# A change to a kernel

A Trainium2 kernel in raw Bass. Each change is traced through the code before it is run; then its result is given, and at the end why.

## The inputs

From the reference program:

~~~python
kernel_name = 'mk_sandwich_d2_jaxref_r4_246f1c'
~~~

The reference program's inputs, by name, type and shape:

~~~text
L0_attn_x: float32 [8, 1024, 256]
L0_attn_W_dq: float32 [256, 64]
L0_attn_W_uq: float32 [64, 256]
L0_attn_W_dkv: float32 [256, 64]
L0_attn_W_uk: float32 [64, 256]
L0_attn_W_uv: float32 [64, 256]
L0_attn_W_o: float32 [256, 256]
L0_ffn_fast_b: float32 [16, 16]
L0_ffn_w_fc: float32 [1024, 256]
L0_ffn_w_proj: float32 [256, 1024]
L0_ffn_u: float32 [1024, 16]
L0_ffn_v: float32 [16, 256]
L0_ffn_gate: float32 []
L1_attn_Wq: float32 [256, 256]
L1_attn_Wk: float32 [256, 256]
L1_attn_Wv: float32 [256, 256]
L1_attn_Wo: float32 [256, 256]
L1_attn_gamma: float32 [16]
L1_attn_beta: float32 [16]
L1_ffn_weight: float32 [256, 256]
L1_ffn_ln_gamma: float32 [256]
L1_ffn_ln_beta: float32 [256]
~~~

## The kernel

This version passes the check below. Parts that the changes do not touch are left out, as marked.

~~~python
from contextlib import ExitStack
import concourse.bass as bass
from concourse import mybir
F32 = mybir.dt.float32
BF16 = mybir.dt.bfloat16
ALU = mybir.AluOpType
ACT = mybir.ActivationFunctionType
AX = mybir.AxisListType
P = 128
EPS = 1e-5
EPS_IN = 1e-3
NEG = -3.0e38
PARTS = 3
Q_SLOT = (1, 2, 0)
K_SLOT = (1, 0, 2)
STACK = 16 * 6
MAIN = 16 * 4
TOP = 16 * 7
class Sizes:
    def __init__(self, x, w_dq, w_fc):
        self.B, self.S, self.D = x.shape
        self.C = w_dq.shape[1]
        self.HID = w_fc.shape[0]
        self.DK = 16
        self.H = self.D // self.DK
        self.DC = self.D // P
        self.HC = self.HID // P
        self.TILES = self.B * self.S // P
        self.G = 4
        self.GT = self.G * P
        self.HPU = 4
        self.UPB = self.H // self.HPU
        self.UNITS = self.B * self.UPB
        self.ST = self.S // P
        assert self.S == 2 * self.GT and 2 * self.C == P and self.DC == 2 and self.H * self.DK == self.D
def build(nc, a, out):
    z = Sizes(a["L0_attn_x"], a["L0_attn_W_dq"], a["L0_ffn_w_fc"])
    with ExitStack() as ctx:
        m = Resident(nc, ctx, z)
        def run(one_pass, *args, **settings):
# ... lines 41 to 52 stand in the diff
class Resident:
    def __init__(self, nc, ctx, z):
        def sb(name, shape, dt=F32):
            return ctx.enter_context(nc.sbuf_tensor(name, shape, dt))
        self.x = sb("x", [P, z.TILES, z.D])
# ... lines 58 to 82 left out
        self.qk_dram = nc.dram_tensor("qk_parts", [PARTS, 2, z.B * z.D, z.S], BF16, kind="Internal").ap()
        self.v_dram = nc.dram_tensor("values", [z.UNITS, P, z.ST, P], F32, kind="Internal").ap()
        self.sums_dram = nc.dram_tensor("sums", [z.B * z.H * 32, z.S], F32, kind="Internal").ap()
        self.inv_dram = nc.dram_tensor("reciprocals", [z.B * z.H, z.S], F32, kind="Internal").ap()
def sems(nc, *names):
    return [nc.alloc_semaphore(n) for n in names]
def wait_alone(eng, sem, value, alone):
    eng.wait_ge(sem, value)
    eng.sem_inc(alone, 1)
def statistics(m, dve, tiles, raw, mv, raw_done, mv_ready, n):
    for t, tile in enumerate(tiles):
        last = dve.bn_stats(raw[:, t, :], tile)
# ... lines 95 to 97 left out
        last = dve.bn_aggr(mv[:, t, :], raw[:, t, :])
# ... lines 99 to 106 left out
def normalise(dve, out, tiles, mv, rs):
    for t, tile in enumerate(tiles):
        last = dve.tensor_scalar(out[:, t, :], tile, mv[:, t, 0:1], rs[:, t:t + 1], ALU.subtract, ALU.mult)
    return last
def turn_group(pe, z, banks, src, ident):
    for c in range(z.DC):
        for t in range(z.G):
            last = pe.transpose(banks[c][:, t * P:(t + 1) * P], src[:, t, c * P:(c + 1) * P], ident[:, :])
    return last
def staggered(eng, groups, ahead, behind, behind_first=False):
    for u in range(2):
        ahead(0, u)
    with eng.Fori(0, groups // 2 - 1) as i:
# ... lines 120 to 125 left out
    for u in range(2):
        behind(groups // 2 - 1, u)
def lagged(eng, groups, *stages):
    rounds, most = groups // 2, max(lag for lag, _ in stages)
# ... lines 130 to 136 left out
    with eng.Fori(most, rounds) as i:
# ... lines 138 to 140 left out
def streamed(eng, groups, *stages):
    most = max(lag for lag, _ in stages)
    def step(i, u, exists):
# ... lines 144 to 148 left out
    for n in range(2 * head):
        step(n // 2, n % 2, lambda lag: lag <= n)
    with eng.Fori(head, groups // 2) as i:
        for u in range(2):
            step(i, u, lambda lag: True)
    for n in range(groups, groups + most):
        step(n // 2, n % 2, lambda lag: n - lag < groups)
def of_group(z, x, n):
    return [x[:, bass.ds(n * z.G + t, 1), :] for t in range(z.G)]
def weights_pass(nc, z, m, a):
    with ExitStack() as ctx:
        def sb(name, shape, dt=F32):
            return ctx.enter_context(nc.sbuf_tensor(name, shape, dt))
# ... lines 162 to 177 left out
        half = sb("half", [P, z.HC + z.DC + 1])
# ... lines 179 to 186 left out
        (loaded, x_loaded, ident_zero, ident_ready, zeros_ready, step, pe_step, drained, total_ready, total_in) = sems(
# ... lines 188 to 202 left out
        for row in range(0, P, z.HPU * z.DK):
            for column, name in ((m.gamma_col, "L1_attn_gamma"), (m.beta_col, "L1_attn_beta")):
                src = a[name].unsqueeze(1).unsqueeze(2).to_broadcast([z.DK, z.HPU, 1])
                loads.append((column[row:row + z.HPU * z.DK, :], src))
        for c in range(z.DC):
            for column, name in ((m.ln_gamma_col, "L1_ffn_ln_gamma"), (m.ln_beta_col, "L1_ffn_ln_beta")):
                loads.append((column[:, c:c + 1], a[name].unsqueeze(1)[c * P:(c + 1) * P, :]))
        @block.sync
        def _(sp):
            for dst, src in loads:
                sp.dma_start(dst, src).then_inc(loaded, 16)
            for b in range(z.B):
                sp.dma_start(m.x[:, b * z.ST:(b + 1) * z.ST, :], a["L0_attn_x"][b].rearrange("(n p) d -> p n d", p=P)
# ... lines 216 to 218 left out
        def _(pool):
# ... lines 220 to 222 left out
            for t in (m.ident, m.ident16):
                pool.affine_select(out=t[:, :], in_=t[:, :], compare_op=ALU.not_equal, fill=1.0, base=0,
                                   pattern=[[-1, P]], channel_multiplier=1).then_inc(ident_ready, 1)
            pool.wait_ge(total_in, 1)
            pool.partition_all_reduce(total[:, :], sums[:, z.HC + z.DC:], P,
                                      bass.bass_isa.ReduceOp.add).then_inc(total_ready, 1)
# ... lines 229 to 231 left out
        def _(dve):
            count = [0]
            def did(ins, name=None):
                count[0] += 1
                ins.then_inc(step, 1)
                dve.wait_ge(step, count[0])
# ... lines 238 to 246 left out
            dve.wait_ge(loaded, 16 * len(loads))
            for dst, rows in ((m.w_uq, slice(0, z.C)), (m.w_uk, slice(z.C, P))):
                did(dve.tensor_copy(dst[rows, :].rearrange("p (n d h) -> p n h d", d=z.DK, h=z.HPU),
                                    uq[rows, :].rearrange("p (n h d) -> p n h d", d=z.DK, h=z.HPU)))
# ... lines 251 to 256 left out
            did(dve.tensor_scalar(half[:, 0:z.HC + z.DC], scale[:, :], 0.5, None, ALU.mult))
            did(dve.tensor_scalar(nhalf[:, 0:z.HC + z.DC], scale[:, :], -0.5, None, ALU.mult))
            for name, w, dst, rows, width, at in ((T_FC, fc, fc_w, z.HC, z.D, 0),
                                                  (T_PROJ, proj, proj_w, z.DC, z.HID, z.HC)):
                view = neg[:, :].rearrange("p (r w) -> p r w", r=rows)
                for r in range(rows):
                    k = at + r
                    by = scale[:, k:k + 1] if name == T_FC else 1.0
                    dve.tensor_scalar(dst[:, r, :], w[:, r, :], half[:, k:k + 1], by, ALU.is_gt, ALU.mult)
                    last = dve.tensor_scalar(view[:, r, :], w[:, r, :], nhalf[:, k:k + 1], by, ALU.is_lt, ALU.mult)
                did(last)
                did(dve.tensor_tensor(dst[:, :, :], dst[:, :, :], view, ALU.subtract), name)
# ... lines 269 to 275 left out
            did(dve.tensor_scalar(half[:, k:k + 1], m.w_mean[:, :], 1e-5, 0.5, ALU.add, ALU.mult))
            did(dve.tensor_scalar(nhalf[:, k:k + 1], half[:, k:k + 1], -1.0, None, ALU.mult))
            did(dve.tensor_scalar(neg[:, 0:z.DC * z.D], ter[:, :, :].rearrange("p c n -> p (c n)"),
                                  nhalf[:, k:k + 1], None, ALU.is_lt))
            did(dve.scalar_tensor_tensor(out=m.w_ter[:, :, :].rearrange("p c n -> p (c n)"),
                                         in0=ter[:, :, :].rearrange("p c n -> p (c n)"), scalar=half[:, k:k + 1],
# ... lines 282 to 294 left out
            for n, (c, k) in enumerate((c, k) for c in range(z.DC) for k in range(z.HID // 512)):
                dst = m.w_fc[:, c, k * 512:(k + 1) * 512]
                take(None, lambda: dve.tensor_copy(dst, m.bank[4][:, :]))
                take("fc", lambda: dve.tensor_tensor(dst, dst, m.bank[5][:, :], ALU.add))
# ... lines 299 to 302 left out
            for w in range(4):
                dst = m.w_qkv[:, :, w * z.D:(w + 1) * z.D] if w < 3 else m.wo1[:, :, :]
                take("qkv", lambda: dve.tensor_copy(dst, m.bank[w][:, :].rearrange("p (c n) -> p c n", c=z.DC)))
            for c in range(z.DC):
                view = m.w_qkv[:, c, 0:2 * z.D].rearrange("p (h f) -> p h f", f=z.DK)
                mean = means[:, c * 2 * z.H:(c + 1) * 2 * z.H]
                did(dve.tensor_reduce(mean, view, AX.X, ALU.add))
                did(dve.tensor_scalar(mean, mean, 1.0 / z.DK, None, ALU.mult))
                did(dve.tensor_tensor(view, view, mean.unsqueeze(2).to_broadcast([P, 2 * z.H, z.DK]), ALU.subtract))
        @block.tensor
        def _(pe):
            pe.wait_ge(loaded, 16 * len(loads))
# ... lines 315 to 323 left out
            pe.wait_ge(step, dve_done[T_PROJ])
            done = pe_done["u_t"]
            for c in range(z.DC):
                for k in range(z.HID // 512):
# ... lines 328 to 333 left out
                    done += 2
                    pe.wait_ge(drained, done)
            for g in range(z.HC // 2):
                if g >= 2:
                    pe.wait_ge(drained, done + g - 1)
# ... lines 339 to 344 left out
            pe.wait_ge(step, dve_done["diag"])
# ... lines 346 to 348 left out
            for w in range(4):
                src = qkv[:, w, :, :] if w < 3 else wo[:, :, :]
                for c in range(z.DC):
                    for o in range(z.DC):
# ... lines 353 to 359 stand in the diff
            return [ctx.enter_context(nc.sbuf_tensor(f"l_{name}{u}", shape, dt)) for u in range(2)]
        raw, mv, sd, rs = sb("raw", [P, G, 6]), sb("mv", [P, G, 2]), sb("sd", [P, G]), sb("rs", [P, G])
        xn, xt, ct = sb("xn", [P, G, z.D]), sb("xt", [P, DC, z.GT]), sb("ct", [P, z.GT])
        parts, rest = sb("parts", [P, PARTS, 4, z.GT], BF16), sb("rest", [P, 4, z.GT])
        vx = sb("vx", [P, G, z.H, 32])
        stored = sems(nc, "l_stored0", "l_stored1")
        (raw_done, mv_ready, sd_ready, rs_ready, xn_ready, turned, xt_ready, c_ready, ct_ready, qk_ready,
         high_done, rest_done, mid_done, low_done, v_ready, vx_ready, ones_ready) = sems(
            nc, "l_raw_done", "l_mv_ready", "l_sd_ready", "l_rs_ready", "l_xn_ready", "l_turned", "l_xt_ready",
            "l_c_ready", "l_ct_ready", "l_qk_ready", "l_high_done", "l_rest_done", "l_mid_done", "l_low_done",
# ... lines 370 to 376 stand in the diff
                sp.sem_inc(stored[u], STORED)
            def store(i, u):
                n = 2 * i + u
                sp.wait_ge(vx_ready, 2 * n + 3)
                for t in range(G):
                    sp.dma_start(m.v_dram[bass.ts(i, z.UPB), :, u * G + t, :].rearrange("g p k -> p g k"),
# ... lines 383 to 391 stand in the diff
        def _(dve):
            for u in range(2):
                last = dve.memset(vx[u][:, :, :, 16:32], 1.0)
            last.then_inc(ones_ready, 1)
# ... lines 396 to 403 left out
            def split(i, u):
                n = 2 * i + u
                dve.wait_ge(low_done, n + 1)
                for j in range(4):
                    dve.wait_ge(high_done, 4 * n + j + 1)
                    dve.tensor_tensor(rest[u][:, j, :], m.bank[QK0 + j][:, :], parts[u][:, 0, j, :],
                                      ALU.subtract).then_inc(rest_done, 1)
                    dve.wait_ge(rest_done, 4 * n + j + 5)
                    dve.tensor_copy(parts[u][:, 1, j, :], rest[u][:, j, :]).then_inc(mid_done, 1)
# ... lines 413 to 418 stand in the diff
                    n = 2 * i + u
                    for j in range(4):
                        wait_alone(pool, mid_done, 4 * n + j + 1, m.alone)
                        last = pool.tensor_tensor(parts[u][:, 2, j, :], rest[u][:, j, :], parts[u][:, 1, j, :],
# ... lines 423 to 425 left out
        def _(act):
# ... lines 427 to 443 left out
            def take_heads(i, u):
                n = 2 * i + u
                act.wait_ge(stored[u], STORED * i + STORED)
                for j in range(4):
                    act.wait_ge(qk_ready, 4 * n + j + 1)
                    act.activation(parts[u][:, 0, j, :], m.bank[QK0 + j][:, :], ACT.Copy).then_inc(high_done, 1)
# ... lines 450 to 458 left out
            with act.Fori(0, GROUPS // 2 - 1) as i:
# ... lines 460 to 468 left out
        def _(pe):
# ... lines 470 to 484 left out
            def heads(i, u):
# ... lines 486 to 492 left out
            def values(i, u, k):
                n = 2 * i + u
                pe.wait_ge(vx_ready, 2 * n + k + 1)
                for t in range(2):
                    cols = slice((2 * k + t) * P, (2 * k + t + 1) * P)
# ... lines 498 to 502 left out
            with pe.Fori(0, GROUPS // 2 - 1) as i:
                for u in range(2):
                    down(i, u)
                    heads(i, u)
                    values(i, u, 0)
                    turn(i + 1, u)
                    values(i, u, 1)
            for u in range(2):
                down(GROUPS // 2 - 1, u)
                heads(GROUPS // 2 - 1, u)
                for k in range(2):
# ... lines 514 to 524 stand in the diff
    ROUNDS = (UNITS - 2) // RING
    assert UNITS == RING * ROUNDS + 2
    ROWS = STACK + 2 if softmax else STACK
    steps = [(h, kt) for h in range(2) for kt in range(4 * (h + 1))]
    STEPS = len(steps)
    DIAG = [s for s, (h, kt) in enumerate(steps) if kt >= 4 * h]
    AHEAD = 2
    PAIRS = 2 if softmax else 3
    SLOTS = 4
    chunks = [(hd, pieces) for hd in range(HPU // 2) for pieces in (
# ... lines 535 to 538 left out
    CH = 2 * CP
    assert CH == 3 * STEPS
    SRING = 3
    EARLY = 9
    with ExitStack() as ctx:
        def sb(name, shape, dt=F32, n=1):
# ... lines 545 to 552 stand in the diff
        stored = sm("stored0", "stored1")
        st_ready, p_ready, masked, pv_done, o_taken = sm("st_ready", "p_ready", "masked", "pv_done", "o_taken")
        LOADED = 16 * 15
        STORED = 16
        SB, OB = 4, (7 if softmax else 6, 7)
        OT = len(set(OB))
        PV, PR, STK, DR = SLOTS, PAIRS, SRING, 2
        if softmax:
            bias, = sb("bias", [P, 512])
            dump = sb("dump", [P, 512], BF16, SRING)
            peak, = sb("peak", [P, HPU * ST, 2])
            npeak, = sb("npeak", [P, HPU * ST])
            split, = sb("split", [P, 2, HPU * ST], BF16)
            rows, = sb("rows", [P, 2, HPU * ST], BF16)
            rows_loaded = sm(*[f"rows_loaded{r}" for r in range(RING)])
            (bias_zero, bias_ready, peak_set, s_ready, s_taken, npeak_ready, high_ready, split_ready,
             rows_ready) = sm("bias_zero", "bias_ready", "peak_set", "s_ready", "s_taken", "npeak_ready",
                              "high_ready", "split_ready", "rows_ready")
            ROWS_LOADED = 16 * 8
# ... lines 572 to 578 stand in the diff
                return slice(0, TOP + 2)
            return slice(0, STACK) if hd < HPU // 2 else slice(0, TOP)
        def q0(s):
            h, kt = steps[s]
            return max(0, kt * P - h * 512)
        def score_bank(s, hd):
            return 2 * ((2 * s + hd // 2) % PAIRS) + hd % 2
        def all_units(eng, unit):
            with eng.Fori(0, ROUNDS) as i:
                for r in range(RING):
                    unit(RING * i + r, r, i, True, True)
            unit(UNITS - 2, 0, ROUNDS, True, False)
            unit(UNITS - 1, 1, ROUNDS, False, False)
        @block.sync
        def _(sp):
            for u in range(2):
# ... lines 595 to 620 stand in the diff
                    at = qs[r][TOP + k:TOP + k + 1, :, :].rearrange("o h (q b i) -> o (h q) b i", b=4, i=32)
                    for b in range(4):
                        sp.dma_start(at[:, :, b, :], rows[32 * b:32 * b + 32, k, :]).then_inc(rows_loaded[r], 16)
            def store(n, h):
                sp.wait_ge(o_taken, 2 * n + h + 1 + OT)
                sp.dma_start(m.sums_dram[bass.ts(n, P), h * 512:(h + 1) * 512], osb[h][:, :]).then_inc(stored[h], 16)
            def unit(n, r, rnd, ahead, far):
                if far:
                    sp.wait_ge(pv_done, STEPS * n + PV)
                    load(n + 2, (r + 2) % RING)
                store(n, 0)
# ... lines 632 to 638 stand in the diff
            all_units(sp, unit)
            for h in range(2):
                sp.wait_ge(stored[h], STORED * (UNITS + 1))
        @block.gpsimd
        def _(pool):
            if softmax:
                pool.memset(bias[:, :], 0.0).then_inc(bias_zero, 1)
# ... lines 646 to 651 stand in the diff
                        pool.wait_ge(d_ready, STEPS * n + s + 1 + DR)
                    wait_alone(pool, p_ready, 2 * STEPS * n + 2 * s + 2 + PR, m.alone)
                    diag = p[s % SLOTS][:, :, q0(s):q0(s) + P]
                    pool.affine_select(out=diag, in_=diag, compare_op=ALU.is_ge, fill=0.0, base=0,
                                       pattern=[[0, HPU], [1, P]], channel_multiplier=-1).then_inc(masked, 1)
            all_units(pool, unit)
        @block.scalar
# ... lines 659 to 664 stand in the diff
                act.activation(osb[h][:, :], m.bank[OB[h]], ACT.Copy).then_inc(o_taken, 1)
            def weights(n, s):
                act.wait_ge(pv_done, STEPS * n + s + 1)
                for k in range(2):
                    act.wait_ge(st_ready, 2 * STEPS * n + 2 * s + k + 1)
                    heads = 2 if softmax or k == 0 else 1
                    at = score_bank(s, 2 * k)
                    act.activation(p[s % SLOTS][:, 2 * k:2 * k + heads, q0(s):512], m.psum[:, at:at + heads, q0(s):512],
                                   ACT.Exp if softmax else ACT.Square, scale=z.DK ** -0.5).then_inc(p_ready, 1)
# ... lines 674 to 679 left out
                    if s == 3:
                        take_sums(n, 0)
                take_sums(n, 1)
            for s in range(AHEAD):
                weights(0, s)
# ... lines 685 to 695 stand in the diff
                    for s in range(STEPS):
                        dve.wait_ge(st_ready, 2 * STEPS * n + 2 * s + 2)
                        bank = m.bank[score_bank(s, 3)][:, q0(s):512]
                        dve.tensor_copy(twin[s % 2][:, q0(s):512], bank).then_inc(twin_ready, 1)
                        dve.wait_ge(pv_done, STEPS * n + s + 1)
                        dve.wait_ge(twin_ready, STEPS * n + s + 1)
                        dve.scalar_tensor_tensor(out=p[s % SLOTS][:, 3, q0(s):512], in0=bank, scalar=1.0 / z.DK,
# ... lines 703 to 709 left out
            dve.wait_ge(bias_ready, 1)
            def maxima(n, a, b):
                for c in range(2 * a, 2 * b):
                    hd, pieces = chunks[c // 2][0] + c % 2 * HPU // 2, chunks[c // 2][1]
                    wait_alone(dve, s_ready, CH * n + c + 1, m.alone)
                    for qt, h, at, w in pieces:
                        piece, dst = m.bank[SB + c % SRING][:, at:at + w], peak[:, hd * ST + qt, h:h + 1]
                        if h < qt // 4:
                            last = dve.tensor_reduce(dst, piece, AX.X, ALU.max)
                        else:
                            last = dve.tensor_tensor_reduce(dump[c % SRING][:, at:at + w], piece, bias[:, 512 - w:], 1.0,
                                                            NEG, ALU.add, ALU.max, dst)
                    last.then_inc(s_taken, 1)
            def largest(n, before):
# ... lines 724 to 732 left out
                dve.transpose(rows[:, :, :].rearrange("p k c -> p (k c)"), split[:, :, :].rearrange("p k c -> p (k c)")
# ... lines 734 to 739 left out
                    maxima(n + 2, 0, EARLY)
            maxima(0, 0, CP)
            largest(0, None)
            maxima(1, 0, EARLY)
            all_units(dve, unit)
# ... lines 745 to 751 stand in the diff
                    pe.wait_ge(s_taken, CH * n + c + 1)
                    for qt, h, at, w in pieces:
                        last = pe.matmul(m.bank[SB + c % SRING][:, at:at + w], qs[r][0:TOP, hd, qt * P:(qt + 1) * P],
                                         ks[r][0:TOP, hd, h * 512:h * 512 + w], start=True, stop=True)
                    last.then_inc(s_ready, 1)
            def scores(n, r, s, k):
                h, kt = steps[s]
                pe.wait_ge(p_ready, 2 * STEPS * n + 2 * s + k + 1)
                if not softmax and k == 0:
                    pe.wait_ge(d_ready, STEPS * n + s + 1)
                for hd in (2 * k, 2 * k + 1):
                    live = operand_rows(hd)
                    last = pe.matmul(m.bank[score_bank(s, hd)][:, q0(s):512], ks[r][live, hd, kt * P:(kt + 1) * P],
                                     qs[r][live, hd, h * 512 + q0(s):(h + 1) * 512], start=True, stop=True)
                last.then_inc(st_ready, 1)
            def weigh(n, r, s):
                h, kt = steps[s]
                pe.wait_ge(p_ready, 2 * STEPS * n + 2 * s + 2 + PR)
                if not softmax:
# ... lines 771 to 775 left out
                for hd in range(HPU):
                    last = pe.matmul(m.bank[OB[h]][32 * hd:32 * hd + 32, q0(s):512], vs[r][:, kt, 32 * hd:32 * hd + 32],
# ... lines 778 to 780 left out
            def operands(n, r, rnd):
                pe.wait_ge(loaded[r], LOADED * rnd + LOADED)
                if softmax:
                    pe.wait_ge(rows_loaded[r], ROWS_LOADED * rnd + ROWS_LOADED)
            def unit(n, r, rnd, ahead, far):
                def some_maxima(k):
                    if not softmax:
                        return
                    half = CH // 2
                    if k < half and ahead:
                        maximum_scores(n + 1, (r + 1) % RING, half + k, half + k + 1)
                    if k >= half and far:
                        if k == half:
                            pe.wait_ge(loaded[(r + 2) % RING], LOADED * (rnd + (r + 2) // RING) + LOADED)
                        maximum_scores(n + 2, (r + 2) % RING, k - half, k - half + 1)
                for s in range(STEPS):
                    t = s + AHEAD
                    there = t < STEPS or ahead
                    if t == STEPS and ahead:
                        operands(n + 1, (r + 1) % RING, rnd + (r + 1) // RING)
                    at = (n, r, t) if t < STEPS else (n + 1, (r + 1) % RING, t - STEPS)
# ... lines 802 to 809 left out
            if softmax:
                pe.wait_ge(loaded[0], LOADED)
                maximum_scores(0, 0, 0, CH)
                pe.wait_ge(loaded[1], LOADED)
# ... lines 814 to 819 left out
def mix_pass(nc, z, m, wo, den_eps, flipped=None):
    tag = "m0" if den_eps is None else "m1"
    G, DC, GROUPS = z.G, z.DC, z.TILES // z.G
    with ExitStack() as ctx:
        def sb(name, shape, dt=F32):
            return [ctx.enter_context(nc.sbuf_tensor(f"{tag}_{name}{u}", shape, dt)) for u in range(2)]
        num, inv, att = sb("num", [P, DC, z.GT]), sb("inv", [P, DC, z.GT]), sb("att", [P, DC, z.GT])
        dens = ctx.enter_context(nc.sbuf_tensor(f"{tag}_dens", [P, z.B, P], F32))
        raw, mv, sd, rs = sb("raw", [P, G, 6]), sb("mv", [P, G, 2]), sb("sd", [P, G]), sb("rs", [P, G])
        moved = sb("moved", [P, G])
        loaded = sems(nc, f"{tag}_loaded0", f"{tag}_loaded1")
        inv_stored = sems(nc, f"{tag}_inv_stored0", f"{tag}_inv_stored1")
        (dens_loaded, padded, inverted, att_ready, y_ready, raw_done, mv_ready, sd_ready, rs_ready,
         moved_ready, shift_ready, added) = sems(nc, *[f"{tag}_{x}" for x in (
             "dens_loaded", "padded", "inverted", "att_ready", "y_ready", "raw_done", "mv_ready",
             "sd_ready", "rs_ready", "moved_ready", "shift_ready", "added")])
        if flipped is not None:
            raw2, mv2, sd2, rs2 = sb("raw2", [P, G, 6]), sb("mv2", [P, G, 2]), sb("sd2", [P, G]), sb("rs2", [P, G])
            offset, xn = sb("offset", [P, G]), sb("xn", [P, G, z.D])
            (raw2_done, mv2_ready, sd2_ready, rs2_ready, offset_ready, xn_ready, turned, flipped_ready) = sems(
# ... lines 840 to 842 left out
        HPC = P // z.DK
        LOADED = 16 * 2 * DC
# ... lines 845 to 849 left out
        def _(sp):
            heads = m.sums_dram.rearrange("(h k) t -> h k t", k=32)
            for b in range(z.B):
                src = heads[z.H * b:z.H * (b + 1), z.DK, :].rearrange("h (s t) -> h s t", t=P)
                sp.dma_start(dens[:, b, :], src).then_inc(dens_loaded, 16)
            def store(b, e):
                sp.wait_ge(inverted, b + 1)
                sp.dma_start(m.inv_dram[bass.ts(b, z.H), :].rearrange("h (s t) -> (h s) t", t=P),
                             dens[:, bass.ds(b, 1), :]).then_inc(inv_stored[e], 16)
            def load(i, u):
                sp.wait_ge(att_ready, 2 * i + u + 1)
                for c in range(DC):
                    src = heads[bass.ds(z.H * i + HPC * c, HPC), 0:z.DK, u * z.GT:(u + 1) * z.GT]
                    sp.dma_start(num[u][:, c, :], src).then_inc(loaded[u], 16)
                    rows = m.inv_dram[bass.ds(z.H * i + HPC * c, HPC), u * z.GT:(u + 1) * z.GT]
                    sp.dma_start(inv[u][:, c, :], rows.unsqueeze(1).to_broadcast([HPC, z.DK, z.GT])
                                 ).then_inc(loaded[u], 16)
            def batch(k, e, more):
                sp.wait_ge(inv_stored[e], 16 * k + 16)
                for u in range(2):
                    load(2 * k + e, u)
                if more:
                    store(2 * k + e + 2, e)
            for e in range(2):
                store(e, e)
            with sp.Fori(0, z.B // 2 - 1) as k:
# ... lines 876 to 880 left out
        def _(dve):
# ... lines 882 to 892 left out
            def add(i, u):
# ... lines 894 to 901 left out
                shift = m.shift[:, bass.ts(n, G)]
# ... lines 903 to 913 left out
            def largest(i, u):
                n = 2 * i + u
                dve.wait_ge(flipped_ready, n + 3)
                dve.tensor_reduce(m.peaks[:, bass.ds(n, 1)], flipped[:, bass.ds(n, 1), :, :].rearrange("p n c t -> p (n c) t"),
# ... lines 918 to 923 left out
        def _(pool):
            pool.sem_inc(att_ready, 2)
            def divide(i, u):
                n = 2 * i + u
                pool.wait_ge(y_ready, n + 1)
                pool.wait_ge(loaded[u], LOADED * i + LOADED)
                pool.sem_inc(m.alone, 1)
                pool.tensor_tensor(att[u][:, :, :], num[u][:, :, :], inv[u][:, :, :], ALU.mult).then_inc(att_ready, 1)
            with pool.Fori(0, GROUPS // 2) as i:
# ... lines 933 to 935 left out
        def _(act):
# ... lines 937 to 943 left out
            def inner(i, u):
# ... lines 945 to 947 left out
                for t, tile in enumerate(of_group(z, m.x, n)):
# ... lines 949 to 951 left out
            def take_turned(i, u):
                n = 2 * i + u
                act.wait_ge(turned, n + 3)
                for c in range(DC):
                    last = act.activation(flipped[:, bass.ds(n, 1), c, :].rearrange("p n t -> p (n t)"),
# ... lines 957 to 964 left out
        def _(pe):
# ... lines 966 to 968 left out
            def project(i, u):
# ... lines 970 to 972 left out
                for t, bank in enumerate(banks(u)):
# ... lines 974 to 993 left out
def add_group(pool, z, m, zt, zt_ready, added, i, u, credit):
    n = 2 * i + u
    wait_alone(pool, zt_ready, n + 1 + credit, m.alone)
    x = m.x[:, bass.ts(n, z.G), :]
    pool.tensor_tensor(x, x, zt[u][:, :, :], ALU.add).then_inc(added, 1)
def mlp_pass(nc, z, m):
    G, DC, HC, GROUPS = z.G, z.DC, z.HC, z.TILES // z.G
    with ExitStack() as ctx:
        def sb(name, shape, dt=F32, n=2):
            return [ctx.enter_context(nc.sbuf_tensor(f"f_{name}{u}", shape, dt)) for u in range(n)]
        raw, mv, sd, rs = sb("raw", [P, G, 6]), sb("mv", [P, G, 2]), sb("sd", [P, G]), sb("rs", [P, G])
        raw2, mv2, sd2, rs2 = sb("raw2", [P, G, 6]), sb("mv2", [P, G, 2]), sb("sd2", [P, G]), sb("rs2", [P, G])
        xn, xt, zt = sb("xn", [P, G, z.D]), sb("xt", [P, DC, z.GT]), sb("zt", [P, G, z.D])
        hid, sq, rest = sb("hid", [P, z.GT], n=2), sb("sq", [P, z.GT], n=2), sb("rest", [P, z.GT], n=4)
        parts = sb("parts", [P, PARTS, HC, z.GT], BF16)
        scaled = ctx.enter_context(nc.sbuf_tensor("f_scaled", [P, G, z.D], F32))
        (raw_done, mv_ready, sd_ready, rs_ready, xn_ready, turned, xt_ready, fc_ready, relu_ready, squared,
         rest_ready, mid_ready, low_ready, y_ready, scaled_ready,
         raw2_done, mv2_ready, sd2_ready, rs2_ready, zt_ready, added) = sems(nc, *["f_" + x for x in (
# ... lines 1013 to 1018 left out
        def _(dve):
# ... lines 1020 to 1030 left out
            def divide(i, u):
                n = 2 * i + u
                for j in range(HC + 1):
                    if j < HC:
                        dve.wait_ge(squared, HC * n + j + 3)
                        dve.tensor_tensor(rest[j % 4][:, :], sq[j % 2][:, :], parts[u][:, 0, j, :], ALU.subtract
                                          ).then_inc(rest_ready, 1)
                    if j:
                        dve.wait_ge(mid_ready, HC * n + j)
                        dve.tensor_tensor(parts[u][:, 2, j - 1, :], rest[(j - 1) % 4][:, :], parts[u][:, 1, j - 1, :],
                                          ALU.subtract).then_inc(low_ready, 1)
            def out(i, u):
# ... lines 1043 to 1045 left out
                dve.tensor_tensor(scaled[:, :, :], m.psum[:, Y0:Y0 + 2, :].rearrange("p b (t d) -> p (b t) d", d=z.D),
                                  m.proj_scale[:, :].unsqueeze(1).to_broadcast([P, G, z.D]), ALU.mult
# ... lines 1048 to 1051 left out
                x = m.x[:, bass.ts(n, G), :]
                dve.tensor_tensor(x, x, zt[u][:, :, :], ALU.add).then_inc(added, 1)
            def two_groups(i, first=False):
                norm(i + 1, 0)
                if not first:
# ... lines 1057 to 1064 left out
            two_groups(0, first=True)
            with dve.Fori(1, GROUPS // 2 - 1) as i:
# ... lines 1067 to 1072 left out
        def _(act):
# ... lines 1074 to 1085 left out
            def rectify(i, u):
                n = 2 * i + u
                for j in range(HC + 2):
# ... lines 1089 to 1094 left out
                    if 0 < j <= HC:
# ... lines 1096 to 1098 left out
                        act.activation(parts[u][:, 0, c, :], hid[c % 2][:, :], ACT.Square)
                        act.activation(sq[c % 2][:, :], hid[c % 2][:, :], ACT.Square).then_inc(squared, 1)
                    if j > 1:
                        c = j - 2
                        act.wait_ge(rest_ready, HC * n + c + 3)
                        act.activation(parts[u][:, 1, c, :], rest[c % 4][:, :], ACT.Copy).then_inc(mid_ready, 1)
            def root2(i, u):
                deviation(act, mv2[u], sd2[u], m.eps, mv2_ready, sd2_ready, 2 * i + u)
            def two_groups(i, first=False):
                root(i + 1, 0)
                if not first:
# ... lines 1110 to 1120 left out
            two_groups(0, first=True)
            with act.Fori(1, GROUPS // 2 - 1) as i:
# ... lines 1123 to 1129 left out
        def _(pe):
# ... lines 1131 to 1147 left out
            def project(i, u):
# ... lines 1149 to 1151 left out
                for t, bank in enumerate(banks):
                    for part in range(PARTS):
                        for j in range(HC):
                            last = pe.matmul(bank, parts[u][:, part, j, t * P:(t + 1) * P], m.w_proj[:, j, :],
                                             start=(part == j == 0), stop=(part == PARTS - 1 and j == HC - 1))
# ... lines 1157 to 1160 left out
            with pe.Fori(0, GROUPS // 2 - 1) as i:
# ... lines 1162 to 1170 left out
def features_pass(nc, z, m):
    G, DC, GROUPS, H2 = z.G, z.DC, z.TILES // z.G, 2 * z.H
    W = 2 * z.D
    with ExitStack() as ctx:
        def sb(name, shape, dt=F32):
            return [ctx.enter_context(nc.sbuf_tensor(f"g_{name}{u}", shape, dt)) for u in range(2)]
        raw, mv, sd, rs = sb("raw", [P, G, 6]), sb("mv", [P, G, 2]), sb("sd", [P, G]), sb("rs", [P, G])
        xn, xt = sb("xn", [P, G, z.D]), sb("xt", [P, DC, z.GT])
        qk, sq = sb("qk", [P, G, W]), sb("sq", [P, W])
        var, hsd, hrs = sb("var", [P, G, H2]), sb("hsd", [P, G, H2]), sb("hrs", [P, G, H2])
        feat = sb("feat", [P, 4, z.GT])
        parts = sb("parts", [P, PARTS, 4, z.GT], BF16)
        rest = ctx.enter_context(nc.sbuf_tensor("g_rest", [P, 4, z.GT], F32))
        vx = sb("vx", [P, G, z.H, 32])
        v_stored, stored = sems(nc, "g_v_stored0", "g_v_stored1"), sems(nc, "g_stored0", "g_stored1")
        (raw_done, mv_ready, sd_ready, rs_ready, xn_ready, turned, xt_ready, qk_ready, qk_taken, sq_ready, var_ready,
         hsd_ready, hrs_ready, qn_ready, ft_ready, feat_ready, high_done, rest_done, mid_done, low_done, v_ready,
         vx_ready, ones_ready) = sems(nc, *["g_" + x for x in (
             "raw_done", "mv_ready", "sd_ready", "rs_ready", "xn_ready", "turned", "xt_ready", "qk_ready", "qk_taken",
             "sq_ready", "var_ready", "hsd_ready", "hrs_ready", "qn_ready", "ft_ready", "feat_ready", "high_done",
# ... lines 1191 to 1197 stand in the diff
                sp.sem_inc(v_stored[u], V_STORED)
                sp.sem_inc(stored[u], STORED)
            def store_values(i, u):
                sp.wait_ge(vx_ready, 2 * (2 * i + u) + 3)
                for t in range(G):
                    sp.dma_start(m.v_dram[bass.ts(i, z.UPB), :, u * G + t, :].rearrange("g p k -> p g k"),
                                 vx[u][:, t, :, :].rearrange("p (g h) k -> p g (h k)", g=z.UPB)).then_inc(v_stored[u], 16)
            def store_features(i, u):
                sp.wait_ge(low_done, 2 * i + u + 2)
                store_parts(sp, z, m, parts[u], stored[u], i, u)
            staggered(sp, GROUPS, store_values, store_features)
            for u in range(2):
                sp.wait_ge(v_stored[u], V_STORED * (GROUPS // 2 + 1))
                sp.wait_ge(stored[u], STORED * (GROUPS // 2 + 1))
        @block.vector
        def _(dve):
# ... lines 1214 to 1226 left out
            def sum_squares(i, u, pair):
                n = 2 * i + u
                for t in (2 * pair, 2 * pair + 1):
                    dve.wait_ge(sq_ready, G * n + t + 1)
                    dve.tensor_reduce(var[u][:, t, :], sq[t % 2][:, :].rearrange("p (h f) -> p h f", f=z.DK), AX.X,
                                      ALU.add).then_inc(var_ready, 1)
            def scale_heads(i, u):
# ... lines 1234 to 1237 left out
                for t in range(G):
                    view = qk[u][:, t, :].rearrange("p (n d h) -> p n d h", d=z.DK, h=z.HPU)
                    inverses = hrs[u][:, t, :].rearrange("p (n h) -> p n h", h=z.HPU).unsqueeze(2)
                    last = dve.tensor_tensor(view, view, inverses.to_broadcast([P, H2 // z.HPU, z.DK, z.HPU]), ALU.mult)
                last.then_inc(qn_ready, 1)
            def split(i, u):
                n = 2 * i + u
                dve.wait_ge(feat_ready, 4 * n + 6)
                dve.wait_ge(stored[u], STORED * i + STORED)
                dve.tensor_copy(parts[u][:, 0, :, :], feat[u][:, :, :]).then_inc(high_done, 1)
                dve.wait_ge(high_done, n + 1)
                dve.wait_ge(low_done, n + 1)
                dve.tensor_tensor(rest[:, :, :], feat[u][:, :, :], parts[u][:, 0, :, :], ALU.subtract).then_inc(rest_done, 1)
                dve.wait_ge(rest_done, n + 3)
                dve.tensor_copy(parts[u][:, 1, :, :], rest[:, :, :]).then_inc(mid_done, 1)
# ... lines 1253 to 1255 left out
        def _(pool):
            pool.sem_inc(low_done, 1)
            with pool.Fori(0, GROUPS // 2) as i:
                for u in range(2):
                    n = 2 * i + u
                    wait_alone(pool, mid_done, n + 1, m.alone)
                    pool.tensor_tensor(parts[u][:, 2, :, :], rest[:, :, :], parts[u][:, 1, :, :], ALU.subtract
                                       ).then_inc(low_done, 1)
        @block.scalar
        def _(act):
# ... lines 1266 to 1278 left out
            def take_heads(i, u, pair):
                n = 2 * i + u
                act.wait_ge(ft_ready, 4 * n + 4)
                for t in (2 * pair, 2 * pair + 1):
# ... lines 1283 to 1285 left out
                    act.activation(qk[u][:, t, :].rearrange("p (n d h) -> p n h d", d=z.DK, h=z.HPU),
                                   m.bank[Q0 + t % 2].rearrange("p (n h d) -> p n h d", d=z.DK, h=z.HPU), ACT.Copy
                                   ).then_inc(qk_taken, 1)
                    if t % 2:
                        act.wait_ge(ones_ready, 1)
                        act.wait_ge(v_stored[u], V_STORED * i + V_STORED)
# ... lines 1292 to 1295 left out
            def root_of_heads(i, u):
                n = 2 * i + u
                act.wait_ge(var_ready, G * n + G + 2)
                act.activation(hsd[u][:, :, :], var[u][:, :, :], ACT.Sqrt, bias=m.eps[:, 0:1], scale=1.0 / z.DK
# ... lines 1300 to 1310 left out
        def _(pe):
# ... lines 1312 to 1319 left out
            def project(i, u):
                n = 2 * i + u
                pe.wait_ge(xt_ready, n + 2)
                for t in range(G):
# ... lines 1324 to 1328 left out
                    if t % 2:
                        pe.wait_ge(vx_ready, 2 * n + t // 2 + 1)
                        for k, tile in enumerate((t - 1, t)):
# ... lines 1332 to 1345 left out
def ternary_pass(nc, z, m, flipped, out):
    G, DC, GROUPS = z.G, z.DC, z.TILES // z.G
    QB, EPS = 128.0, 1e-5
    og = out.rearrange("b s d -> (b s) d").rearrange("(n p) d -> p n d", p=P)
    with ExitStack() as ctx:
        def sb(name, shape, dt=F32):
            return [ctx.enter_context(nc.sbuf_tensor(f"t_{name}{u}", shape, dt)) for u in range(2)]
        raw, mv, sd, rs = sb("raw", [P, G, 6]), sb("mv", [P, G, 2]), sb("sd", [P, G]), sb("rs", [P, G])
        offset, grs, zt = sb("offset", [P, G]), sb("grs", [P, G]), sb("zt", [P, G, z.D])
        large, xt = sb("large", [P, DC, z.GT]), sb("xt", [P, DC, z.GT])
        one = lambda name: ctx.enter_context(nc.sbuf_tensor("t_" + name, [P, 1], F32))
        peak, gamma, inv, factor, gain, gain2 = (one(x) for x in ("peak", "gamma", "inv", "factor", "gain", "gain2"))
        stored = sems(nc, "t_stored0", "t_stored1")
        (peak_ready, gamma_ready, setup, enlarged, xt_ready, y_ready, raw_done, mv_ready, sd_ready, rs_ready,
         grs_ready, offset_ready, shifted, zt_ready, added) = sems(nc, *["t_" + x for x in (
# ... lines 1361 to 1367 left out
        def _(sp):
            with sp.Fori(0, GROUPS // 2) as i:
                for u in range(2):
                    n = 2 * i + u
                    sp.wait_ge(added, n + 3)
                    sp.dma_start(og[:, bass.ts(n, G), :], m.x[:, bass.ts(n, G), :]).then_inc(stored[u], 16)
            for u in range(2):
                sp.wait_ge(stored[u], 16 * (GROUPS // 2))
        @block.vector
        def _(dve):
# ... lines 1378 to 1402 left out
            def scales(i, u):
# ... lines 1404 to 1410 left out
                dve.tensor_tensor(offset[u][:, :], m.shift[:, bass.ts(n, G)], offset[u][:, :], ALU.subtract
# ... lines 1412 to 1419 left out
        def _(pool):
            pool.wait_ge(peak_ready, 1)
            pool.partition_all_reduce(gamma[:, :], peak[:, :], P, bass.bass_isa.ReduceOp.max).then_inc(gamma_ready, 1)
# ... lines 1423 to 1473 left out
~~~

## The check

Each version is built for the chip and then run in the instruction-level simulator with its race detector on. The run must end, and the outputs must be finite and agree with the reference within bounds. A version can fail by a data race, a semaphore race, a deadlock, NaN or inf, wrong values, a read of memory that it has not written, or a refusal by the build. The simulator fills memory that was never written with NaN and refuses most reads of bytes that still belong to an earlier tile.

## Change 1, to the kernel above

~~~diff
--- before.py
+++ after.py
@@ -41,12 +41,15 @@
             with nc.cleanup_on_exit():
                 one_pass(nc, z, m, *args, **settings)
         run(weights_pass, a)
-        run(latent_pass)
-        run(attend_pass, softmax=True)
+        with (nc.sbuf_tensor("first_q", [P, z.HPU, z.S], BF16) as first_q,
+              nc.sbuf_tensor("first_k", [P, z.HPU, z.S], BF16) as first_k,
+              nc.sbuf_tensor("first_v", [P, z.ST, P], F32) as first_v):
+            run(latent_pass, (first_q, first_k, first_v))
+            run(attend_pass, (first_q, first_k, first_v), softmax=True)
         run(mix_pass, m.wo0, None)
         run(mlp_pass)
         run(features_pass)
-        run(attend_pass, softmax=False)
+        run(attend_pass, None, softmax=False)
         with nc.sbuf_tensor("flipped", [P, z.TILES // z.G, z.DC, z.GT], F32) as flipped:
             run(mix_pass, m.wo1, EPS, flipped)
             run(ternary_pass, flipped, out)
@@ -353,7 +356,7 @@
                         col = c * z.D + o * P
                         last = pe.transpose(m.bank[w][:, col:col + P], src[:, o, c * P:(c + 1) * P], m.ident[:, :])
                 last.then_inc(pe_step, 1)
-def latent_pass(nc, z, m):
+def latent_pass(nc, z, m, first):
     G, DC, GROUPS = z.G, z.DC, z.TILES // z.G
     with ExitStack() as ctx:
         def sb(name, shape, dt=F32):
@@ -370,7 +373,8 @@
             "l_v_ready", "l_vx_ready", "l_ones_ready")
         block = ctx.enter_context(nc.Block())
         T0, CB, QK0, VB = 0, 2, 3, 7
-        STORED = 16 * (PARTS * 4 + G)
+        STORED = 16 * (PARTS * 2 + G)
+        first_set, first_loaded = sems(nc, "l_first_set", "l_first_loaded")
         @block.sync
         def _(sp):
             for u in range(2):
@@ -383,9 +387,17 @@
                                  vx[u][:, t, :, :].rearrange("p (g h) k -> p g (h k)", g=z.UPB)).then_inc(stored[u], 16)
                 sp.wait_ge(low_done, n + 3)
                 store_parts(sp, z, m, parts[u], stored[u], i, u)
-            with sp.Fori(0, GROUPS // 2) as i:
+            for n in range(4):
+                store(n // 2, n % 2)
+            for u in range(2):
+                sp.wait_ge(stored[u], STORED * 2)
+            sp.wait_ge(first_set, 4)
+            for dst, src in unit_operands(z, m, *first, 0):
+                sp.dma_start(dst, src).then_inc(first_loaded, 16)
+            with sp.Fori(2, GROUPS // 2) as i:
                 for u in range(2):
                     store(i, u)
+            sp.wait_ge(first_loaded, 16 * 15)
             for u in range(2):
                 sp.wait_ge(stored[u], STORED * (GROUPS // 2 + 1))
         @block.vector
@@ -413,6 +425,7 @@
             staggered(dve, GROUPS, norm, split)
         @block.gpsimd
         def _(pool):
+            set_rows(z, pool, first[0], first[1], True, first_set, 0)
             pool.sem_inc(low_done, 2)
             with pool.Fori(0, GROUPS // 2) as i:
                 for u in range(2):
@@ -514,11 +527,36 @@
                     values(GROUPS // 2 - 1, u, k)
 def store_parts(eng, z, m, parts, stored, i, u):
     for part in range(PARTS):
-        for j in range(4):
-            slot = (Q_SLOT, K_SLOT)[j // 2][part]
-            eng.dma_start(m.qk_dram[slot, j // 2, bass.ds(i * z.D + (j % 2) * P, P), u * z.GT:(u + 1) * z.GT],
-                          parts[:, part, j, :]).then_inc(stored, 16)
-def attend_pass(nc, z, m, softmax):
+        for which in range(2):
+            slot = (Q_SLOT, K_SLOT)[which][part]
+            rows = m.qk_dram[slot, which, bass.ts(i, z.D), u * z.GT:(u + 1) * z.GT].rearrange("(c p) t -> p c t", p=P)
+            eng.dma_start(rows, parts[:, part, 2 * which:2 * which + 2, :]).then_inc(stored, 16)
+def set_rows(z, eng, q, k, softmax, step, done):
+    low, high = slice(32, MAIN), slice(STACK, P)
+    some, wide = slice(z.HPU // 2, z.HPU), slice(0, z.HPU if softmax else z.HPU // 2)
+    for tile, rows, heads, fill in ((q, low, some, 0.0), (q, high, wide, 0.0), (k, low, some, 0.0), (k, high, wide, 1.0)):
+        eng.memset(tile[rows, heads, :], fill).then_inc(step, 1)
+        done += 1
+        eng.wait_ge(step, done)
+def unit_operands(z, m, q_tile, k_tile, v_tile, n):
+    q, k = [tile[:, :, :].rearrange("p h t -> p (h t)") for tile in (q_tile, k_tile)]
+    parts = [m.qk_dram[:, which, bass.ts(n, z.HPU * z.DK), :].rearrange("g (d h) t -> d g (h t)", h=z.HPU)
+             for which in range(2)]
+    half = z.S * z.HPU // 2
+    pairs = []
+    for par, runs in enumerate((((0, 1, 2, 0, 2), (32, 2, 2, 0, 2), (64, 0, 0, 1, 2)),
+                                ((64, 1, 2, 0, 2), (96, 2, 1, 1, 1), (0, 2, 1, 0, 1), (16, 0, 0, 1, 2)))):
+        heads = slice(par * half, (par + 1) * half)
+        for row, q_slot, q_wide, k_slot, groups in runs:
+            into = slice(row, row + z.DK * groups)
+            src = parts[0][:, q_slot:q_slot + (1 if q_wide else groups), heads]
+            if q_wide:
+                src = src.to_broadcast([z.DK, groups, half])
+            pairs.append((q[into, heads], src))
+            pairs.append((k[into, heads], parts[1][:, k_slot:k_slot + groups, heads]))
+    pairs.append((v_tile[:, :, :], m.v_dram[bass.ts(n, 1), :, :, :].rearrange("n p k c -> p (n k) c")))
+    return pairs
+def attend_pass(nc, z, m, first, softmax):
     tag = "a" if softmax else "b"
     RING = 3
     HPU, ST, UNITS = z.HPU, z.ST, z.UNITS
@@ -545,8 +583,11 @@
             return [ctx.enter_context(nc.sbuf_tensor(f"{tag}_{name}{u}", shape, dt)) for u in range(n)]
         def sm(*names):
             return sems(nc, *[f"{tag}_{x}" for x in names])
-        qs, ks = sb("qs", [P, HPU, z.S], BF16, RING), sb("ks", [P, HPU, z.S], BF16, RING)
-        vs = sb("vs", [P, ST, P], F32, RING)
+        PRE = 1 if first else 0
+        qs, ks = sb("qs", [P, HPU, z.S], BF16, RING - PRE), sb("ks", [P, HPU, z.S], BF16, RING - PRE)
+        vs = sb("vs", [P, ST, P], F32, RING - PRE)
+        if first:
+            qs, ks, vs = [first[0]] + qs, [first[1]] + ks, [first[2]] + vs
         p = sb("p", [P, HPU, 512], F32, SLOTS)
         osb = sb("osb", [P, 512], F32, 2)
         loaded = sm(*[f"loaded{r}" for r in range(RING)])
@@ -572,7 +613,7 @@
         else:
             twin = sb("twin", [P, 512], F32, 2)
             twin_ready, d_ready = sm("twin_ready", "d_ready")
-        rows_set, = sm("rows_set")
+        rows_set, q_set, k_set = sm("rows_set", "q_set", "k_set")
         block = ctx.enter_context(nc.Block())
         def operand_rows(hd):
             if softmax:
@@ -595,26 +636,12 @@
                 sp.sem_inc(stored[u], STORED)
             def load(n, r):
                 if not isinstance(n, int) or n >= RING:
-                    sp.wait_ge(rows_set, RING)
+                    sp.wait_ge(rows_set, 4 * (RING - 1))
                 else:
-                    sp.wait_ge(rows_set, n + 1)
-                q, k = [tile[:, :, :].rearrange("p h t -> p (h t)") for tile in (qs[r], ks[r])]
-                parts = [m.qk_dram[:, which, bass.ts(n, HPU * z.DK), :].rearrange("g (d h) t -> d g (h t)", h=HPU)
-                         for which in range(2)]
-                half = z.S * HPU // 2
-                for par, runs in enumerate((((0, 1, 2, 0, 2), (32, 2, 2, 0, 2), (64, 0, 0, 1, 2)),
-                                            ((64, 1, 2, 0, 2), (96, 2, 1, 1, 1), (0, 2, 1, 0, 1), (16, 0, 0, 1, 2)))):
-                    heads = slice(par * half, (par + 1) * half)
-                    for row, q_slot, q_wide, k_slot, groups in runs:
-                        into = slice(row, row + z.DK * groups)
-                        src = parts[0][:, q_slot:q_slot + (1 if q_wide else groups), heads]
-                        if q_wide:
-                            src = src.to_broadcast([z.DK, groups, half])
-                        sp.dma_start(q[into, heads], src).then_inc(loaded[r], 16)
-                        sp.dma_start(k[into, heads], parts[1][:, k_slot:k_slot + groups, heads]
-                                     ).then_inc(loaded[r], 16)
-                sp.dma_start(vs[r][:, :, :], m.v_dram[bass.ts(n, 1), :, :, :].rearrange("n p k c -> p (n k) c")
-                             ).then_inc(loaded[r], 16)
+                    sp.wait_ge(rows_set, 4 * n)
+                pairs = unit_operands(z, m, qs[r], ks[r], vs[r], n)
+                for dst, src in pairs:
+                    sp.dma_start(dst, src).then_inc(loaded[r], 16)
             def load_rows(n, r):
                 sp.wait_ge(rows_ready, n + 1)
                 for k in range(2):
@@ -632,7 +659,13 @@
                 if softmax and ahead:
                     load_rows(n + 1, (r + 1) % RING)
                 store(n, 1)
-            load(0, 0)
+            if first:
+                sp.sem_inc(loaded[0], LOADED)
+            else:
+                pairs = unit_operands(z, m, qs[0], ks[0], vs[0], 0)
+                sp.wait_ge(q_set, 2)
+                for dst, src in pairs[0:-1:2]:
+                    sp.dma_start(dst, src).then_inc(loaded[0], 16)
             load(1, 1)
             if softmax:
                 load_rows(0, 0)
@@ -646,6 +679,14 @@
                 pool.wait_ge(bias_zero, 1)
                 pool.affine_select(out=bias[:, 512 - P:], in_=bias[:, 512 - P:], compare_op=ALU.is_ge, fill=NEG,
                                    base=0, pattern=[[-1, P]], channel_multiplier=1).then_inc(bias_ready, 1)
+            if first:
+                pool.wait_ge(bias_ready, 1)
+                for r in range(1, RING):
+                    set_rows(z, pool, qs[r], ks[r], softmax, rows_set, 4 * (r - 1))
+            else:
+                pool.memset(ks[0][32:MAIN, HPU // 2:HPU, :], 0.0).then_inc(k_set, 1)
+                pool.memset(ks[0][STACK:P, 0:HPU // 2, :], 1.0).then_inc(k_set, 1)
+                pool.wait_ge(k_set, 2)
             def unit(n, r, rnd, ahead, far):
                 for d, s in enumerate(DIAG):
                     if not softmax:
@@ -659,6 +700,12 @@
         def _(act):
             act.sem_inc(p_ready, PR)
             act.sem_inc(o_taken, OT)
+            if not first:
+                pairs = unit_operands(z, m, qs[0], ks[0], vs[0], 0)
+                act.wait_ge(k_set, 2)
+                for dst, src in pairs[1:-1:2]:
+                    act.dma_start(dst, src).then_inc(loaded[0], 16)
+                act.dma_start(*pairs[-1]).then_inc(loaded[0], 16)
             def take_sums(n, h):
                 act.wait_ge(pv_done, STEPS * n + (4, STEPS)[h] + PV)
                 act.wait_ge(stored[h], STORED * n + STORED)
@@ -685,11 +732,11 @@
             all_units(act, unit)
         @block.vector
         def _(dve):
-            for r in range(RING):
-                for tile, fill in ((qs[r], 0.0), (ks[r], 1.0)):
-                    dve.memset(tile[32:MAIN, HPU // 2:HPU, :], 0.0)
-                    last = dve.memset(tile[STACK:P, 0:(HPU if softmax else HPU // 2), :], fill)
-                last.then_inc(rows_set, 1)
+            if not first:
+                dve.memset(qs[0][32:MAIN, HPU // 2:HPU, :], 0.0).then_inc(q_set, 1)
+                dve.memset(qs[0][STACK:P, 0:HPU // 2, :], 0.0).then_inc(q_set, 1)
+                for r in range(1, RING):
+                    set_rows(z, dve, qs[r], ks[r], softmax, rows_set, 4 * (r - 1))
             if not softmax:
                 dve.sem_inc(d_ready, DR)
                 def unit(n, r, rnd, ahead, far):
@@ -745,7 +792,6 @@
         @block.tensor
         def _(pe):
             pe.sem_inc(pv_done, PV)
-            pe.wait_ge(rows_set, RING)
             def maximum_scores(n, r, a, b):
                 for c in range(a, b):
                     hd, pieces = chunks[c // 2][0] + c % 2 * HPU // 2, chunks[c // 2][1]
@@ -1191,7 +1237,7 @@
              "rest_done", "mid_done", "low_done", "v_ready", "vx_ready", "ones_ready")])
         block = ctx.enter_context(nc.Block())
         T0, Q0, VB, F0 = 0, 2, 4, 5
-        V_STORED, STORED = 16 * G, 16 * PARTS * 4
+        V_STORED, STORED = 16 * G, 16 * PARTS * 2
         @block.sync
         def _(sp):
             for u in range(2):
~~~

### Trace

1. Hunks in order.
 - build: three outer tiles `first_q`, `first_k`, `first_v`, handed to `latent_pass` and the softmax `attend_pass`; the second attend gets `None`.
 - latent: `STORED` becomes 16*(PARTS*2+G); new semaphores `first_set`, `first_loaded`; sp unrolls four stores, fills the first tiles, then runs `Fori(2, ...)`; pool runs `set_rows`.
 - `store_parts`: six DMAs instead of twelve. New helpers `set_rows`, `unit_operands`.
 - attend: rings shortened by `PRE`; `q_set`, `k_set` added; new `rows_set` thresholds; unit 0 loaded differently; memsets moved to pool or split between pool and DVE; pe's `rows_set` wait removed.
 - features: `STORED` is 16*PARTS*2.

2. Counts in `store_parts`. The old loop was 3 parts × 4 j; the new one is 3 × 2 = 6 DMAs of 16. A latent store adds G = 4 value DMAs, so 10*16 = 160 = 16*(3*2+4). Features: 6*16 = 96 = 16*3*2. Both constants agree with the DMAs.

3. Addresses in `store_parts`. Old: row `i*D + (j%2)*P + p`, slot by `j//2`. New: `"(c p) t -> p c t"` over `bass.ts(i, z.D)` gives row i*256 + c*128 + p, and the source `parts[:, part, 2*which:2*which+2, :]` has j = 2*which + c. Shapes are [128, 2, 512] on both sides; the SBUF side keeps partitions in dim 0. Same bytes land.

4. Can sp's `wait_ge(stored[u], STORED * 2)` be met early by store(1,u), already issued on the same semaphore? The Trainium skill's DMA page warns that two in-flight DMAs sharing a semaphore can fill each other's count. The credit is 160, store(0,u) takes it to 320. store_parts(1,0) needs `low_done >= 5`, credit 2 plus groups 0, 1, 2; group 2's parts come after `act.wait_ge(stored[u], STORED * i + STORED)` with i = 1, which is 320. The value DMAs of store(1,u) wait on `vx_ready >= 2n+3`; the lines that write vx are left out, but the passing act wait on the same count already depends on store(1,u) not contributing early. So 320 means exactly the credit plus store(0,u).

5. Do those stores hold everything unit 0 reads? `unit_operands(..., 0)` reads qk rows 0:64 of every slot, over all 1024 columns, and `v_dram[0]`. store(0,0) and store(0,1) write batch 0's 256 rows in two 512-column halves, and units 0–3's value tiles for both u. Waits on both u cover them. Stores still in flight belong to batch 1: rows 256:512, units 4–7. They are disjoint from the reads; later batches are higher still.

6. Can latent hang? sp waits for `first_set >= 4`, produced by pool's four memsets at its start, each with its own wait 1, 2, 3, 4. Pool then posts `low_done` credit 2, later than before but waiting on nothing external. Groups 4 and 5 need stored 480, and store(1,u) has already been issued by sp. After the 15 DMAs sp resumes at i = 2. The trips are 0, 1 unrolled, then 2..GROUPS/2-1: none skipped or doubled. The final wait STORED*(GROUPS//2+1) is still credit plus GROUPS/2 stores. No cycle.

7. First tiles before the first read. Pool memsets q and k on [32:64] of heads 2:4 and [96:128] of all four heads (q 0, k 0 then 1), before the DMA through `first_set`. Pairs: 3 + 4 runs, two each, plus v = 15, matching `wait_ge(first_loaded, 16 * 15)`. Even heads-half rows: 0:32, 32:64, 64:96 by DMA, 96:128 by memset. Odd half: 0:16, 16:32, 64:96, 96:112 by DMA, 32:64 and 112:128 by memset. All 128 rows are written, under names that outlive the pass. The final sp wait precedes the block's end.

8. Attend, softmax. `sp.sem_inc(loaded[0], LOADED)` supplies 240 = 16*15, standing for the preloaded unit. Unit 3 reuses slot 0 after `pv_done >= STEPS*1 + PV`, so unit 0's PE reads are over. Pool counts rows_set 1–4 on r = 1 and 5–8 on r = 2. load(1,1) waits 4*1; register-valued loads wait 4*(3-1) = 8. Each equals the memsets it needs. Pool first waits `bias_ready`, which its own affine_select raises, so sp's load of unit 1 is only delayed.

9. What did the removed `pe.wait_ge(rows_set, RING)` protect? PE reading memset rows. PE now gets there through `loaded[r]`: those DMAs are issued by sp after `rows_set`, and the full 240 arrives only after them. Slot 0 in softmax was set in the previous pass. The chain memset, rows_set, sp, DMA, loaded, PE is closed by `sp.wait_ge(rows_set, 4 * n)` for slot 1 and by `sp.wait_ge(rows_set, 4 * (RING - 1))` for slot 2.

10. Attend, non-softmax slot 0. DVE memsets q twice with `q_set`; pool memsets k twice with `k_set`. sp waits q_set 2 and issues `pairs[0:-1:2]`, indices 0..12, seven q loads. act waits k_set 2 and issues `pairs[1:-1:2]`, seven k loads, and `pairs[-1]`, the values. 7 + 7 + 1 = 15, so `loaded[0]` reaches 240 only with all of them; no smaller threshold is waited on, so two issuers cannot satisfy it early. Plain DMAs from ACT are HWDGE. Unit 3's sp load adds to it only after unit 0's pv_done. Fills match: k low 0, k high 1.0 on heads 0:2. Heads 2:3 need rows 0:112, of which 96:112 come by DMA.

11. DVE there runs `set_rows` for r = 1, 2 with waits on its own increments, then `d_ready` credit; PE waits on that, and DVE waits for nothing else first. No hang.

12. Space. Attend softmax holds the same three sets, one now outside. Latent grows by 8 + 8 + 4 = 20 KiB. Its printed large tiles (xn 8, xt 8, ct 4, parts 24, rest 16, vx 16) make 76, so about 96 KiB. Softmax attend uses qs 24, ks 24, vs 12, p 32, osb 4, bias 2, dump 3, about 101 KiB above the same residents, and it already fits. Latent therefore fits.

13. Weighing. No fault was found. The riskiest new access is the read of batch 0 from `qk_dram` during the latent pass; `sp.wait_ge(stored[u], STORED * 2)`, with act's own wait holding back store(1,u), closes it. Residual doubt lies in left-out vx lines and the two-queue semaphore. The forecast is that the version passes.

Verdict before the run: it passes the check (chance of passing: 86 in 100).

### Result

The version passed the check. It also gave the right result on a Trainium2 chip.

## Why change 1 passed

A near version failed with a data race:

~~~text
RaceCondition: Serialization hazard (Pool instruction with Q7 core 0 writing SBUF partitions 32-47 then Pool instruction with Q7 core 2 writing SBUF partitions 32-47): the earlier instruction is Pool instruction #14 and engine Pool is only synchronized with Pool instructions through #11 when the current instruction issues; two Q7 cores both reading, or both writing, the same 16 SBUF partitions at the same time can corrupt data and hang the Pool engine (seen on trn2 hardware). Make the Pool engine wait for the earlier instruction's completion before it issues the current one.
Earlier instruction:
[cut]
~~~

From that version to this one (the hunks that bear on the fault; 6 others are left out):

~~~diff
--- before.py
+++ after.py
@@ -426,5 +426,5 @@
         @block.gpsimd
         def _(pool):
-            set_rows(z, pool, first[0], pool, first[1], True).then_inc(first_set, 1)
+            set_rows(z, pool, first[0], first[1], True, first_set, 0)
             pool.sem_inc(low_done, 2)
             with pool.Fori(0, GROUPS // 2) as i:
@@ -532,9 +532,11 @@
             rows = m.qk_dram[slot, which, bass.ts(i, z.D), u * z.GT:(u + 1) * z.GT].rearrange("(c p) t -> p c t", p=P)
             eng.dma_start(rows, parts[:, part, 2 * which:2 * which + 2, :]).then_inc(stored, 16)
-def set_rows(z, q_eng, q, k_eng, k, softmax):
-    q_eng.memset(q[32:MAIN, z.HPU // 2:z.HPU, :], 0.0)
-    q_eng.memset(q[STACK:P, 0:(z.HPU if softmax else z.HPU // 2), :], 0.0)
-    k_eng.memset(k[32:MAIN, z.HPU // 2:z.HPU, :], 0.0)
-    return k_eng.memset(k[STACK:P, 0:(z.HPU if softmax else z.HPU // 2), :], 1.0)
+def set_rows(z, eng, q, k, softmax, step, done):
+    low, high = slice(32, MAIN), slice(STACK, P)
+    some, wide = slice(z.HPU // 2, z.HPU), slice(0, z.HPU if softmax else z.HPU // 2)
+    for tile, rows, heads, fill in ((q, low, some, 0.0), (q, high, wide, 0.0), (k, low, some, 0.0), (k, high, wide, 1.0)):
+        eng.memset(tile[rows, heads, :], fill).then_inc(step, 1)
+        done += 1
+        eng.wait_ge(step, done)
 def unit_operands(z, m, q_tile, k_tile, v_tile, n):
     q, k = [tile[:, :, :].rearrange("p h t -> p (h t)") for tile in (q_tile, k_tile)]
@@ -679,9 +681,11 @@
                                    base=0, pattern=[[-1, P]], channel_multiplier=1).then_inc(bias_ready, 1)
             if first:
+                pool.wait_ge(bias_ready, 1)
                 for r in range(1, RING):
-                    set_rows(z, pool, qs[r], pool, ks[r], softmax).then_inc(rows_set, 1)
+                    set_rows(z, pool, qs[r], ks[r], softmax, rows_set, 4 * (r - 1))
             else:
-                pool.memset(ks[0][32:MAIN, HPU // 2:HPU, :], 0.0)
+                pool.memset(ks[0][32:MAIN, HPU // 2:HPU, :], 0.0).then_inc(k_set, 1)
                 pool.memset(ks[0][STACK:P, 0:HPU // 2, :], 1.0).then_inc(k_set, 1)
+                pool.wait_ge(k_set, 2)
             def unit(n, r, rnd, ahead, far):
                 for d, s in enumerate(DIAG):
~~~

The easiest place to break is Pool's own order. `set_rows` on `pool` writes `tile[32:MAIN]` and `tile[STACK:P]`. Cores are counted from the operand's start partition, a settled rule that the message bears out, so core 0 serves 32-47 in the low memset. In an instruction starting at partition 0, such as the latent pass's `pool.tensor_tensor(parts[u][:, 2, j, :], ...)`, core 2 serves 32-47. The Trainium skill's GPSIMD page says consecutive Pool instructions are no barrier between cores; the message adds that two cores writing the same 16 partitions is itself a hazard, even at different bytes.

`eng.wait_ge(step, done)` after every memset closes this. Its fourth wait precedes the loop, whose `wait_alone` waits on `mid_done` and does not cover the memsets.

The near version's `set_rows` had no wait and ended with `return k_eng.memset(...)`; `first_set` was raised on that last memset, and Pool's printed lines do not wait on it. Its message, core 0 then core 2 on 32-47, fits a low memset followed by a start-0 instruction; the pair is not named, so the latent `tensor_tensor` is only likely. `pool.wait_ge(bias_ready, 1)` guards the attend memsets' neighbour on Pool likewise; that place alone was not run.

The trace in hindsight. The forecast was right, but the deciding risk was not tested. Step 6 saw "each with its own wait 1, 2, 3, 4" and step 8 "Pool first waits `bias_ready`", both only for hangs or delay. Step 13 named another access as riskiest.

Step 7 is false at "16:32": the run `(16, 0, 0, 1, 2)` has two groups of 16, so the DMA writes 16:48, over part of the memset of 32:64. `first_set` orders it and all 128 rows are still written.

Step 4 partly rests on left-out `vx` lines and on what the passing code already depends on; the pass settles that doubt, and step 10's two-queue `loaded[0]`, for this run.

To carry over. When memsets at start partitions such as 32 or 96 move onto Pool, check that a wait or an explicit drain on Pool itself covers each one's completion before an instruction with another start partition in which a different core writes the same 16 partitions, even at different bytes.
